# A change to a kernel

A Trainium2 kernel in raw Bass. Each change is traced through the code before it is run; then its result is given, and at the end why.

## The inputs

From the reference program:

~~~python
kernel_name = 'mk_perceiver_d2_seqx_r4_7ed8b7'
~~~

The reference program's inputs, by name, type and shape:

~~~text
x: float32 [16, 64, 256]
ctx_768: float32 [16, 1601, 192]
mask_BxS_bf1: bool [16, 64]
mask_BxS2_bf1: bool [16, 1601]
L0_xattn_Wq: float32 [256, 256]
L0_xattn_bq: float32 [256]
L0_xattn_Wk: float32 [192, 256]
L0_xattn_bk: float32 [256]
L0_xattn_Wv: float32 [192, 256]
L0_xattn_bv: float32 [256]
L0_xattn_Wo: float32 [256, 256]
L0_xattn_bo: float32 [256]
L0_attn_Wh: float32 [256, 256]
L0_attn_bh: float32 [256]
L0_attn_Wq: float32 [256, 256]
L0_attn_bq: float32 [256]
L0_attn_Wk: float32 [256, 256]
L0_attn_bk: float32 [256]
L0_attn_Wv: float32 [256, 256]
L0_attn_bv: float32 [256]
L0_attn_beta: float32 [256]
L0_attn_ln_w: float32 [256]
L0_attn_ln_b: float32 [256]
L0_attn_Wo: float32 [256, 256]
L0_attn_bo: float32 [256]
L0_ffn_gate_w: float32 [16, 256]
L0_ffn_w_gate: float32 [16, 256, 128]
L0_ffn_w_up: float32 [16, 256, 128]
L0_ffn_w_down: float32 [16, 128, 256]
L0_ffn_ws_gate: float32 [256, 128]
L0_ffn_ws_up: float32 [256, 128]
L0_ffn_ws_down: float32 [128, 256]
L1_xattn_Wq: float32 [256, 128]
L1_xattn_Wk: float32 [192, 128]
L1_xattn_Wv: float32 [192, 256]
L1_xattn_W_film_in: float32 [256, 512]
L1_xattn_b_film_in: float32 [512]
L1_xattn_W_film_out: float32 [256, 512]
L1_xattn_b_film_out: float32 [512]
L1_xattn_g_norm_in: float32 [256]
L1_xattn_b_norm_in: float32 [256]
L1_xattn_g_norm_out: float32 [256]
L1_xattn_b_norm_out: float32 [256]
L1_xattn_g_ffn: float32 [256]
L1_xattn_b_ffn: float32 [256]
L1_xattn_W1: float32 [256, 1024]
L1_xattn_b1: float32 [1024]
L1_xattn_W2: float32 [1024, 256]
L1_xattn_b2: float32 [256]
L1_xattn_log_dt: float32 [256]
L1_xattn_A_re: float32 [256, 64]
L1_xattn_A_im: float32 [256, 64]
L1_xattn_C_re: float32 [256, 64]
L1_xattn_C_im: float32 [256, 64]
L1_xattn_D_skip: float32 [256]
L1_xattn_mod_gate: float32 []
L1_attn_q_w: float32 [256, 256]
L1_attn_k_w: float32 [256, 256]
L1_attn_v_w: float32 [256, 256]
L1_attn_w1: float32 [32, 256]
L1_attn_w2: float32 [1024, 32]
L1_attn_conv_w: float32 [1024, 3]
L1_attn_bt_w: float32 [32, 256]
L1_attn_bt_b: float32 [32]
L1_attn_o_w: float32 [256, 512]
L1_attn_omega: float32 [1, 1, 1, 2]
L1_attn_phi: float32 [1, 1, 1, 2]
L1_ffn_gate_w: float32 [256, 8]
L1_ffn_w1: float32 [8, 256, 1024]
L1_ffn_w2: float32 [8, 1024, 256]
~~~

## The kernel

This version passes the check below. Parts that the changes do not touch are left out, as marked.

~~~python
from contextlib import ExitStack
import concourse.bass as bass
from concourse import mybir
ALU = mybir.AluOpType
ACT = mybir.ActivationFunctionType
AX = mybir.AxisListType
F32 = mybir.dt.float32
U32 = mybir.dt.uint32
U8 = mybir.dt.uint8
ds = bass.ds
P = 128
B, T, D = 16, 64, 256
TILES = B * T // P
KD = D // P
C, CH = 192, 96
NK = 1601
KC = -(-NK // P)
# ... lines 18 to 23 left out
class Core:
    def __init__(self, nc, ctx, ins):
        self.nc, self.ctx, self.ins = nc, ctx, ins
        self.x = ctx.enter_context(nc.sbuf_tensor("x_resident", [P, TILES, D], F32))
        self.ident = ctx.enter_context(nc.sbuf_tensor("ident", [P, P], F32))
# ... lines 29 to 37 left out
        for sem, value in waits:
# ... lines 39 to 41 left out
    def sem(self, name):
        return self.ctx.enter_context(self.nc.semaphore(name))
    def stage(self, build):
        with ExitStack() as stack:
            taken = []
            def sem(name):
                taken.append(stack.enter_context(self.nc.semaphore(name)))
                return taken[-1]
# ... lines 50 to 52 left out
            with self.nc.Block() as block:
                @block.gpsimd
                def _(pool):
                    first = 0
                    for n in range(1, len(numbers) + 1):
                        if n == len(numbers) or numbers[n] != numbers[n - 1] + 1:
                            pool.sem_clear(range(numbers[first], numbers[n - 1] + 1))
                            first = n
class Chain:
    def __init__(self, sem, eng, base=0):
        self.sem, self.eng, self.base, self.n = sem, eng, base, 0
# ... lines 64 to 70 left out
    def link(self, ins):
        self.step(ins)
        self.wait()
class LayerNorm:
    def __init__(self, core, stack, name, transposed=True, source=None, affine=None):
        self.core, self.name = core, name
        self.source, self.affine = source or core.x, affine
        nc = core.nc
        sb = lambda n, s: stack.enter_context(nc.sbuf_tensor(f"{name}_ln_{n}", s, F32))
        self.stats = sb("stats", [P, TILES, 6])
        self.mv = sb("mean_var", [P, TILES, 2])
# ... lines 82 to 106 left out
    def tensor(self, pe):
        for g in range(TILES // 2):
            pe.wait_ge(self.xn_ready, 2 * g + 2)
            for k in range(KD):
                for u in range(2):
                    last = self.core.nc.tensor.transpose(
# ... lines 113 to 159 left out
def cross_attention(core):
    nc, ins, ps, flat = core.nc, core.ins, core.psum, core.flat
    DH, PAIRS = 16, 8
    with ExitStack() as stack:
        sb = lambda n, s: stack.enter_context(nc.sbuf_tensor(f"xa_{n}", s, F32))
        sem = lambda n: core.sem(f"xa_{n}")
# ... lines 166 to 176 left out
        prob = sb("prob", [P, 2, NK])
        probT = sb("probT", [P, KC, P])
# ... lines 179 to 191 left out
        t_ps, t_act, t_dve = sem("probs_turned"), sem("probT_by_act"), sem("probT_by_dve")
# ... lines 193 to 386 left out
def linear_attention(core):
    nc, ins, ps = core.nc, core.ins, core.psum
    PAIRS = TILES // 2
    with ExitStack() as stack:
        sb = lambda n, s: stack.enter_context(nc.sbuf_tensor(f"la_{n}", s, F32))
        sem = lambda n: core.sem(f"la_{n}")
# ... lines 393 to 404 left out
        stats, mv, std = sb("stats", [P, 2, 6]), sb("mv", [P, 2, 2]), sb("std", [P, 2])
# ... lines 406 to 550 left out
def experts_top2(core):
    nc, ins, ps = core.nc, core.ins, core.psum
    E, M, SCALE = 16, 128, 2.5
    with ExitStack() as stack:
        sb = lambda n, s, t=F32: stack.enter_context(nc.sbuf_tensor(f"m2_{n}", s, t))
        sem = lambda n: core.sem(f"m2_{n}")
# ... lines 557 to 561 left out
        top, at = sb("top", [P, TILES, 8]), sb("at", [P, TILES, 8], U32)
# ... lines 563 to 646 left out
        def _(dve):
# ... lines 648 to 669 left out
            def turn(j, slot, e):
# ... lines 671 to 674 left out
                for g in range(4):
                    dve.wait_ge(y_ps, 4 * j + g + 1)
                    for t in (2 * g, 2 * g + 1):
                        w = route[:, ds(e, 1), t] if not isinstance(e, int) else route[:, e:e + 1, t]
                        last = v.scalar_tensor_tensor(core.x[:, t, :], ps[:, 4 + g, (t % 2) * D:(t % 2 + 1) * D],
# ... lines 680 to 693 left out
        self.core = core
# ... lines 695 to 780 left out
        sb = lambda n, s: stack.enter_context(nc.sbuf_tensor(f"powers_{n}", s, F32))
# ... lines 782 to 813 left out
def topk_attention(core, xn, cT, ln):
    nc, ins, ps, flat = core.nc, core.ins, core.psum, core.flat
    H, DH, PAIRS, TOP = 4, 32, 2, 32
    MASKED, TAKEN = 1e30, -3e38
    with ExitStack() as stack:
        sb = lambda n, s, t=F32: stack.enter_context(nc.sbuf_tensor(f"tk_{n}", s, t))
        sem = lambda n: core.sem(f"tk_{n}")
        wq, wkT = sb("wq", [P, KD, P]), sb("wkT", [P, C])
        qT = sb("qT", [P, TILES * P])
        qw = sb("qw", [CH, 2, H, TILES * P])
# ... lines 824 to 827 left out
        s, left = sb("scores", [P, 2, NK]), sb("left", [P, 2, NK])
# ... lines 829 to 841 left out
        t_ps, t_sb, c_ps, cs_ready, f_ps, f_sb = sem("attn_turned"), sem("attnT_ready"), sem("c_in_psum"), sem("c_scaled"), sem("c_folded"), sem("folded_ready")
# ... lines 843 to 868 left out
        def _(pool):
# ... lines 870 to 877 left out
            with pool.Fori(0, TILES) as i:
# ... lines 879 to 884 left out
                nc.gpsimd.tensor_copy(tmt[:], tmask[:, ds(2 * i, 2)]).then_inc(tmt_ready, 1)
                for u in range(4):
                    pool.wait_ge(e_done, 4 * i + u + 1)
                    nc.gpsimd.tensor_tensor(e_all[:], e_all[:], e_left[:], ALU.subtract).then_inc(a_ready, 1)
# ... lines 889 to 896 left out
        def _(pe):
# ... lines 898 to 926 left out
            def weigh(i, h, g):
# ... lines 928 to 931 left out
                for c in (KC - 1, *range(KC - 1)):
                    mm = nc.tensor.transpose(flat[0:width(c), TCOL + c * P:TCOL + (c + 1) * P],
                                             e_all[:, c * P:c * P + width(c)], core.ident[:])
                    if c in (KC - 1, KC - 2):
                        mm.then_inc(t_ps, 1)
# ... lines 937 to 957 left out
        def _(act):
# ... lines 959 to 964 left out
            for n in range(2):
                for h in range(H):
                    for c in range(2):
                        act.wait_ge(qw_ps, g + 1)
                        nc.scalar.activation(qw[:, c, h, n * 512:(n + 1) * 512], ps[0:CH, g % 4, :], ACT.Copy).then_inc(qw_sb, 1)
                        g += 1
            with act.Fori(0, TILES) as i:
                def bring(u):
# ... lines 973 to 977 left out
                    nc.scalar.activation(s[:, u % 2, :], flat[:, 0:NK], ACT.Copy).then_inc(s_sb, 1)
                def exps(u):
                    n, one = 4 * i + u, slice(u % 2, u % 2 + 1)
                    act.wait_ge(picked, n + 1)
                    act.wait_ge(t_ps, 2 * n)
# ... lines 983 to 987 left out
                    nc.scalar.activation(e_left[:], left[:, u % 2, :], ACT.Exp, bias=nmax[:, one]).then_inc(e_done, 1)
                def rest(u):
                    n = 4 * i + u
                    act.wait_ge(t_ps, 2 * n + 1)
                    nc.scalar.activation(aT[0:KLAST, KC - 1, :], ps[0:KLAST, 7, 0:P], ACT.Copy).then_inc(t_sb, 1)
                    act.wait_ge(t_ps, 2 * n + 2)
                    nc.scalar.activation(aT[:, 0:KC - 1, :].rearrange("p a b -> p (a b)"),
                                         flat[:, TCOL:TCOL + (KC - 1) * P], ACT.Copy).then_inc(t_sb, 1)
                    act.wait_ge(c_ps, n + 1)
                    act.wait_ge(scale_ready, n + 1)
                    nc.scalar.activation(cs[:], flat[:, CCOL:CCOL + C], ACT.Copy, scale=scale[:, u % 2:u % 2 + 1]).then_inc(cs_ready, 1)
                    act.wait_ge(f_ps, n + 1)
                    nc.scalar.activation(part[:, u % 2, :, ds((2 * i + u // 2) * T, T)],
                                         ps[0:CH, 4, 0:2 * T].rearrange("p (c t) -> p c t", c=2), ACT.Copy).then_inc(f_sb, 1)
# ... lines 1002 to 1012 left out
        def _(dve):
            ln.vector(dve)
            with dve.Fori(0, TILES) as i:
                for u in range(4):
# ... lines 1017 to 1019 left out
                    for r in range(TOP // 8):
                        best = top[:, u % 2, 8 * r:8 * r + 8]
                        src = s[:, u % 2, :] if r == 0 else left[:, u % 2, :]
# ... lines 1023 to 1030 left out
            nc.vector.tensor_tensor(cT[:], part[:, 0], part[:, 1], ALU.add).then_inc(c_done, 1)
def filtered_ffn(core, xn, cT, kernel):
    nc, ins, ps = core.nc, core.ins, core.psum
    HID = 1024
    NT = TILES * P
    with ExitStack() as stack:
        sb = lambda n, s: stack.enter_context(nc.sbuf_tensor(f"ff_{n}", s, F32))
        sem = lambda n: core.sem(f"ff_{n}")
# ... lines 1039 to 1050 left out
        with ExitStack() as inner:
# ... lines 1052 to 1054 left out
            def _(sp):
                for dst, n in ((params, "params"), (gate, None), (wv, "wv"), (wf, "film"), (film_bias, "film_bias"),
                               (w1, "w1"), (w2, "w2"), (b1, "b1"), (b2, "b2")):
                    src = ins["ff_" + n] if n else ins["ff_gate"].broadcast_to([P, 1])
                    sp.dma_start(dst[:], src).then_inc(w_loaded, 16)
# ... lines 1060 to 1084 left out
            def _(act):
                ln.scalar(act)
                for n in range(2):
                    for m in range(KD):
                        act.wait_ge(ct_ps, 2 * n + m + 1)
                        nc.scalar.activation(ct[:, m, n * 512:(n + 1) * 512], ps[:, 4 + 2 * n + m, :],
                                             ACT.Copy).then_inc(ct_sb, 1)
# ... lines 1092 to 1129 left out
        with ExitStack() as inner:
            block = inner.enter_context(nc.Block())
            @block.tensor
            def _(pe):
                pe.wait_ge(y_ready, 2)
                for g in range(TILES // 2):
                    for u in range(2):
                        for k in range(KD):
                            mm = nc.tensor.transpose(ps[:, g, (2 * u + k) * P:(2 * u + k + 1) * P],
                                                     y[:, k, (2 * g + u) * P:(2 * g + u + 1) * P], core.ident[:])
# ... lines 1140 to 1203 left out
def filtered_cross_attention(core):
    nc = core.nc
    with ExitStack() as stack:
        ln = LayerNorm(core, stack, "tk")
        cT = stack.enter_context(nc.sbuf_tensor("cT", [CH, 2, TILES * P], F32))
        topk_attention(core, ln.xn, cT, ln)
        filtered_ffn(core, ln.xn, cT, core.filter.kernel)
def path_attention(core):
    nc, ins, ps, flat = core.nc, core.ins, core.psum, core.flat
    G, NT = 4, TILES * P
    LEVELS = (2, 4, 8, 16, 32)
    with ExitStack() as stack:
        sb = lambda n, s: stack.enter_context(nc.sbuf_tensor(f"pa_{n}", s, F32))
        sem = lambda n: core.sem(f"pa_{n}")
        w, wb, q, k = (sb(n, [P, G, NT]) for n in ("w", "wb", "q", "k"))
        v2 = sb("v2", [P, B, P])
        wo = sb("wo", [P, KD, 2, D])
# ... lines 1221 to 1230 stand in the diff
        with ExitStack() as inner:
            ln = LayerNorm(core, inner, "pa")
            isb = lambda n, s: inner.enter_context(nc.sbuf_tensor(f"pa_{n}", s, F32))
            w1, w2 = isb("w1", [P, KD, 32]), isb("w2", [32, 2, G, P])
            w32 = isb("w32", [32, NT])
# ... lines 1236 to 1248 left out
            SLABS = [("k", k), ("q", q), ("beta", wb)]
            @block.sync
            def _(sp):
                for dst, n in ((w1, "w1"), (w2, "w2"), (conv, "conv"), (bb, "beta_bias"), (wv, "wv"), (wo, "wo")):
                    sp.dma_start(dst[:], ins["pa_" + n]).then_inc(w_loaded, 16)
# ... lines 1254 to 1256 left out
                    sp.dma_start(wsm[:, m % 2], ins["pa_" + SLABS[m // G][0]][m % G]).then_inc(slab_loaded[m % 2], 16)
            @block.gpsimd
            def _(pool):
                c = Chain(chained, pool)
                g = nc.gpsimd
# ... lines 1262 to 1272 stand in the diff
                    select(causal[rows, :], [[-1, T]], 0, 1, -1e30)
                def same_blocks(s, o):
                    c.link(g.memset(o, 1.0))
                    select(o, [[-s, P // s], [0, s]], 0, 1, 0.0)
                    select(o, [[s, P // s], [0, s]], s - 1, -1, 0.0)
# ... lines 1278 to 1293 stand in the diff
                same_blocks(16, blocks[:])
                g.memset(same[:], 0.0).then_inc(masks, 1)
            @block.tensor
            def _(pe):
# ... lines 1298 to 1334 left out
                for b in range(B):
# ... lines 1336 to 1345 left out
            def _(act):
                ln.scalar(act)
                for n in range(2):
                    act.wait_ge(l_ps, n + 1)
                    nc.scalar.activation(w32[:, n * 512:(n + 1) * 512], ps[0:32, 4 + n, :], ACT.Copy).then_inc(l_sb, 1)
                act.wait_ge(w_loaded, 6 * 16)
                m = 0
                for g in range(G):
                    for a in range(2):
                        for n in range(2):
                            act.wait_ge(r_ps, 4 * g + 2 * a + n + 1)
                            act.wait_ge(c_done, 2 * g)
                            nc.scalar.activation(raw[:, a, n * 512:(n + 1) * 512], ps[:, 2 * a + n, :],
                                                 ACT.Copy).then_inc(r_sb, 1)
                    for _ in range(3):
                        kind, dst = SLABS[m // G]
                        for n in range(2):
                            act.wait_ge(p_ps, 2 * m + n + 1)
                            o = dst[:, m % G, n * 512:(n + 1) * 512]
                            if kind == "beta":
                                nc.scalar.activation(o, ps[:, 6 + n, :], ACT.Sigmoid, bias=bb[:, m % G:m % G + 1]).then_inc(p_sb, 1)
                            else:
                                nc.scalar.activation(o, ps[:, 6 + n, :], ACT.Copy).then_inc(p_sb, 1)
# ... lines 1369 to 1375 left out
                for n in range(4):
                    act.wait_ge(v_ps, n + 1)
                    nc.scalar.activation(v2[:, 4 * n:4 * n + 4, :].rearrange("p b c -> p (b c)"), ps[:, n, :],
                                         ACT.Copy).then_inc(v_sb, 1)
            @block.vector
            def _(dve):
# ... lines 1382 to 1384 left out
                sixteens = core.ident[:].rearrange("p (a b c) -> p b a c", b=2, c=16)
                for r in range(2):
                    c.step(v.reduce_sum(pair_mask[:, r:r + 1], sixteens[:, r], AX.XY))
                by = lambda a: a.rearrange("p (b t) -> p b t", b=B)
                for g in range(G):
                    dve.wait_ge(r_sb, 4 * g + 4)
                    dve.wait_ge(n_used, g)
                    for a in range(2):
                        src, o = by(raw[:, a, :]), by(ab[:, a, :])
                        c.link(v.tensor_scalar(o, src, conv[:, a, g, 2:3], None, ALU.mult))
                        c.link(v.scalar_tensor_tensor(o[:, :, 1:T], src[:, :, 0:T - 1], conv[:, a, g, 1:2], o[:, :, 1:T],
                                                      ALU.mult, ALU.add))
                        v.scalar_tensor_tensor(o[:, :, 2:T], src[:, :, 0:T - 2], conv[:, a, g, 0:1], o[:, :, 2:T],
                                               ALU.mult, ALU.add).then_inc(c_done, 1)
                    dve.wait_ge(s_done, g + 1)
                    wide = lambda a: a.unsqueeze(1).broadcast_to([P, B, T])
# ... lines 1401 to 1406 left out
                    c.link(v.reciprocal(ab[:, 0, :], ab[:, 0, :]))
                    v.tensor_tensor(wg, wg, ab[:, 0, :], ALU.mult).then_inc(n_used, 1)
                dve.wait_ge(p_sb, 24)
                dve.wait_ge(n_used, G)
# ... lines 1411 to 1424 stand in the diff
        o = sb("o", [P, 16, 16])
# ... lines 1426 to 1436 stand in the diff
            ("logits_in_psum", "logits_ready", "max_step", "shifted", "exp_done", "sum_step", "den_ready"))
        pt_ps, pt_sb, o_ps, o_sb, ot_ps, ot_sb, y_ps, y_done = (sem(n) for n in
            ("prob_turned", "probT_ready", "o_in_psum", "o_ready", "o_turned", "oT_ready", "y_in_psum", "y_done"))
        NL = len(LEVELS)
        NI = NL - 1
        half = (slice(0, T), slice(T, P))
        with ExitStack() as inner:
            block = inner.enter_context(nc.Block())
            four = lambda m: m.unsqueeze(1).broadcast_to([P, 4, m.shape[-1]])
            strip = lambda j: slice(32 * j, 32 * j + 32)
            pairs = lambda m: m.rearrange("p (r c) -> p r c", r=2).unsqueeze(1).broadcast_to([P, 4, 2, T])
# ... lines 1448 to 1475 stand in the diff
                                pool.wait_ge(x_ps, G * (NI * b + n - 2) + g + 1)
                            g_.tensor_tensor(split(cT[:, n % 2, g]), both(mt[:, g]), pairs(levelT[:, n, :]), ALU.mult
                                             ).then_inc(level_ready, 1)
                        if n == 1:
                            if not first:
                                pool.wait_ge(log_ps, G * b)
                            for r in range(2):
                                g_.tensor_tensor(qt[:, :, r, :], q[:, :, cols],
                                                 pair_mask[:, r:r + 1].unsqueeze(2).broadcast_to([P, G, T]), ALU.mult
                                                 ).then_inc(qk_ready, 1)
                            g_.tensor_copy(kt[:], k[:, :, cols]).then_inc(qk_ready, 1)
                    g_.tensor_copy(vt[:], v2[:, ds(b, 1), :].rearrange("p a c -> p (a c)")).then_inc(vt_ready, 1)
                batch(0, True)
                with pool.Fori(1, B) as b:
                    batch(b, False)
# ... lines 1491 to 1517 stand in the diff
                def weigh(b):
                    pe.wait_ge(pt_sb, 2 * b + 2)
# ... lines 1520 to 1580 stand in the diff
                        pe.wait_ge(level_ready, G * (NL * b + NL - 1) + g + 1)
                        pe.wait_ge(first_sb, G * b + g + 1)
                        for j in range(4):
# ... lines 1584 to 1604 stand in the diff
                pe.wait_ge(ot_sb, KD * B)
                for t in range(TILES):
                    for c in range(KD):
                        for r in range(2):
                            mm = mmul(ps[:, t, 0:D], oT[:, c, r, t * P:(t + 1) * P],
                                      wo[:, c, r, :], start=(c + r == 0), stop=(c + r == 2))
                    mm.then_inc(y_ps, 1)
            @block.scalar
            def _(act):
# ... lines 1614 to 1621 stand in the diff
                    a.activation(prob[:], prob[:], ACT.Exp, bias=core.zero[:]).then_inc(e_done, 1)
# ... lines 1623 to 1656 stand in the diff
                    for g in range(G):
# ... lines 1658 to 1664 stand in the diff
                batch(B - 1, False, True)
                exponentials(B - 1)
                probs_turned(B - 1)
                out_turned(B - 1)
            @block.vector
            def _(dve):
                v = nc.vector
# ... lines 1672 to 1678 stand in the diff
                    v.tensor_reduce(mx[:], prob[:], AX.X, ALU.max).then_inc(max_step, 1)
                    dve.wait_ge(max_step, b + 1)
                    v.tensor_tensor(prob[:], prob[:], mx[:].unsqueeze(2).broadcast_to([P, 16, T]), ALU.subtract).then_inc(shifted, 1)
                def sums(b):
                    dve.wait_ge(e_done, b + 1)
                    v.tensor_reduce(den[:], prob[:], AX.X, ALU.add).then_inc(sum_step, 1)
                    dve.wait_ge(sum_step, b + 1)
                    v.reciprocal(den[:], den[:]).then_inc(den_ready, 1)
                def divide(b):
# ... lines 1688 to 1730 stand in the diff
                for step in (log_out, shift, sums, divide):
                    step(B - 1)
                for t in range(TILES):
                    dve.wait_ge(y_ps, t + 1)
                    v.tensor_tensor(core.x[:, t, :], ps[:, t, 0:D], core.x[:, t, :],
                                    ALU.add).then_inc(y_done, 1)
def expert_choice(core):
    nc, ins, ps = core.nc, core.ins, core.psum
    E, HID, CAP = 8, 1024, 16
    J, SLOTS = HID // P, B * CAP
    NT, PER = TILES * P, SLOTS // TILES
    with ExitStack() as stack:
        sb = lambda n, s, t=F32: stack.enter_context(nc.sbuf_tensor(f"ec_{n}", s, t))
        sem = lambda n: core.sem(f"ec_{n}")
# ... lines 1745 to 1750 left out
        top = sb("top", [E, B, 8])
# ... lines 1752 to 1761 left out
        pt_ps, pt_sb, slot_ready, st_ps, hot_ready, weighted = (sem(n) for n in ("p_turned", "pT_ready", "slots_ready", "slots_turned", "hot_ready", "hot_weighted"))
# ... lines 1763 to 1766 left out
        def _(sp):
            def load(e, s):
                sp.dma_start(w1[:, s], ins["ec_w1"][ds(e, 1)].rearrange("a p k n -> p (a k) n")).then_inc(e_loaded[s], 16)
                sp.dma_start(w2[:, s], ins["ec_w2"][ds(e, 1)].rearrange("a p j n -> p (a j) n")).then_inc(e_loaded[s], 16)
# ... lines 1771 to 1787 left out
        def _(pe):
            mmul = nc.tensor.matmul
# ... lines 1790 to 1792 left out
            for t in range(TILES):
                for k in range(KD):
                    mm = mmul(ps[:, 4, t * E:(t + 1) * E], ln.xnT[:, k, t * P:(t + 1) * P], wg[:, k, :],
# ... lines 1796 to 1798 left out
            for t in range(TILES):
                mm = nc.tensor.transpose(ps[0:E, 5 + t // 4, (t % 4) * P:(t % 4 + 1) * P], p[:, t, :], core.ident[:])
            mm.then_inc(pt_ps, 1)
            pe.wait_ge(slot_ready, 1)
            for t in range(TILES):
                mm = nc.tensor.transpose(ps[:, 7, t * E:(t + 1) * E], cum[:, t * P:(t + 1) * P], core.ident[0:E, 0:E])
# ... lines 1805 to 1854 left out
        def _(act):
# ... lines 1856 to 1859 left out
            for n in range(2):
                nc.scalar.activation(pT[:, n * 512:(n + 1) * 512], ps[0:E, 5 + n, :], ACT.Copy).then_inc(pt_sb, 1)
            for t in range(TILES):
                act.wait_ge(xin_ps, t + 1)
                nc.scalar.activation(xin[:, :, :, t * PER:(t + 1) * PER],
                                     ps[:, t % 4, :].rearrange("p (k e n) -> p k e n", k=KD, e=E), ACT.Copy).then_inc(xin_sb, 1)
# ... lines 1866 to 1871 left out
            for t in range(TILES):
                for n in range(2):
# ... lines 1874 to 1876 left out
                    nc.scalar.activation(hotT[:, t % 2, 4 * n:4 * n + 4, :].rearrange("p e n -> p (e n)"),
                                         ps[:, 2 * (t % 2) + n, :], ACT.Copy).then_inc(ht_sb, 1)
        @block.vector
        def _(dve):
# ... lines 1881 to 1884 left out
            logits = ps[:, 4, 0:TILES * E].rearrange("p (t e) -> p t e", e=E)
            c.link(v.tensor_reduce(red[:], logits, AX.X, ALU.max))
            v.tensor_tensor(p[:], logits, by_expert(red[:]), ALU.subtract).then_inc(shifted, 1)
# ... lines 1888 to 1891 left out
            dve.wait_ge(pt_sb, 2)
# ... lines 1893 to 1909 left out
            with dve.Fori(0, E) as e:
                for m in range(2):
                    dve.wait_ge(y_ps, 2 * e + m + 1)
                    v.tensor_copy(y[:, ds(e, 1), m, :].rearrange("p a n -> p (a n)"), ps[:, 4 + m, 0:D]).then_inc(y_sb, 1)
# ... lines 1914 to 1918 left out
        core = Core(nc, ctx, ins)
        start(core)
        core.filter = None
# ... lines 1922 to 1936 left out
def laid_out(i, np):
# ... lines 1938 to 1941 left out
    def half(a):
# ... lines 1943 to 2008 left out
def kernel(**inputs):
# ... lines 2010 to 2014 left out
    for name, a in laid_out({k: np.asarray(v) for k, v in inputs.items()}, np).items():
        a = np.ascontiguousarray(a)
        arrays[f"in_{name}"] = a
        ins[name] = nc.dram_tensor(f"in_{name}", a.shape, mybir.dt.from_np(a.dtype), kind="ExternalInput").ap()
# ... lines 2019 to 2023 left out
~~~

## The check

Each version is built for the chip and then run in the instruction-level simulator with its race detector on. The run must end, and the outputs must be finite and agree with the reference within bounds. A version can fail by a data race, a semaphore race, a deadlock, NaN or inf, wrong values, a read of memory that it has not written, or a refusal by the build. The simulator fills memory that was never written with NaN and refuses most reads of bytes that still belong to an earlier tile. The race detector takes semaphore waits and drains, with what follows from them, as order. Queue order serves between TensorE's matmuls and transposes, except in the row-tile case below; on another engine it does not order a compute instruction's write after an earlier compute instruction's read, whatever the distance. It also counts as data races, when nothing orders them, two engines on one PSUM bank and 32-partition quadrant, reads included; two matmuls from different row tiles of one tiling mode into one bank and quadrant; and two Pool instructions in which different Q7 cores both read or both write the same 16 partitions, the cores being counted from each operand's start partition. A wait on an engine's compute instruction covers its earlier compute instructions. Most reads of SBUF or PSUM bytes last written under another tensor's name are refused, padding included.

## Change 1, to the kernel above

~~~diff
--- before.py
+++ after.py
@@ -1221,10 +1221,9 @@
         upper, mincl = sb("upper", [P, P]), sb("minus_upper_incl", [P, P])
         same = sb("same_block", [P, P])
         levelT = sb("levelT", [P, len(LEVELS), P])
-        first, firstT = sb("minus_first", [P, P]), sb("minus_firstT", [P, P])
+        below_pair, firstT = sb("minus_first", [P, P]), sb("minus_firstT", [P, P])
         below, causal = sb("below", [P, T]), sb("causal", [P, T])
-        upper_c, first_c, firstT_c, ident_c = (sb(n, [P, T]) for n in
-            ("upper_compact", "minus_first_compact", "minus_firstT_compact", "ident_compact"))
+        upper_c, mincl_c = sb("upper_compact", [P, T]), sb("minus_upper_incl_compact", [P, T])
         pair_mask = sb("pair_mask", [P, 2])
         masks, chained = sem("masks"), sem("mask_step")
         proj_done = sem("projected")
@@ -1262,11 +1261,11 @@
                 select = lambda o, pattern, base, cm, fill, op=ALU.is_ge: c.link(g.affine_select(
                     out=o, in_=o, compare_op=op, fill=fill, base=base, pattern=pattern, channel_multiplier=cm))
                 c.step(g.memset(eps[:], 1e-6))
-                for o, value in ((upper, 1.0), (mincl, -1.0), (below, 1.0), (causal, 0.0), (first, 1.0)):
+                for o, value in ((upper, 1.0), (mincl, -1.0), (below, 1.0), (causal, 0.0), (below_pair, 1.0)):
                     c.link(g.memset(o[:], value))
                 select(upper[:], [[1, P]], -1, -1, 0.0)
                 select(mincl[:], [[1, P]], 0, -1, 0.0)
-                select(first[:], [[-1, P]], -1, 1, 0.0)
+                select(below_pair[:], [[-1, P]], -1, 1, 0.0)
                 for h in range(2):
                     rows = slice(T * h, T * h + T)
                     select(below[rows, :], [[-1, T]], -1, 1, 0.0)
@@ -1278,16 +1277,15 @@
                 same_blocks(2, same[:])
                 c.link(g.tensor_tensor(firstT[:], same[:], upper[:], ALU.mult))
                 c.link(g.tensor_scalar(firstT[:], firstT[:], -1.0, None, ALU.mult))
-                c.link(g.tensor_tensor(first[:], same[:], first[:], ALU.mult))
-                c.link(g.tensor_scalar(first[:], first[:], -1.0, None, ALU.mult))
+                c.link(g.tensor_tensor(below_pair[:], same[:], below_pair[:], ALU.mult))
+                c.link(g.tensor_scalar(below_pair[:], below_pair[:], -1.0, None, ALU.mult))
                 for n, s in enumerate(LEVELS):
                     m = levelT[:, n, :]
                     same_blocks(2 * s, m)
                     c.link(g.tensor_tensor(m, m, same[:], ALU.subtract))
                     c.link(g.tensor_tensor(same[:], m, same[:], ALU.add))
                     c.link(g.tensor_tensor(m, m, upper[:], ALU.mult))
-                c.link(g.tensor_tensor(mincl[:], mincl[:], same[:], ALU.mult))
-                for compact, full in ((upper_c, upper), (first_c, first), (firstT_c, firstT), (ident_c, core.ident)):
+                for compact, full in ((upper_c, upper), (mincl_c, mincl)):
                     for h in range(2):
                         rows = slice(T * h, T * h + T)
                         c.link(g.tensor_copy(compact[rows, :], full[rows, rows]))
@@ -1411,14 +1409,14 @@
                 v.scalar_tensor_tensor(wb[:], wb[:], 2.0, w[:], ALU.mult, ALU.mult).then_inc(b_done, 1)
         mt = sb("mt", [P, G, 4, T])
         cT = sb("cT", [P, 2, G, 4, P])
-        inv, invT, x = sb("inv", [P, G, 4, T]), sb("invT", [P, G, 4, T]), sb("x", [P, G, 4, T])
-        invT_bd, x_bd = sb("invT_bd", [P, G, 4, 2, T]), sb("x_bd", [P, G, 4, 2, T])
-        moving = sb("moving", [P, 4, G, T])
+        inv, invT, x = (sb(n, [P, G, 4, P]) for n in ("inv", "invT", "x"))
+        moving = sb("moving", [P, 2, G, 2, T])
         wt, wbt, qt = (sb(n, [P, G, 2, T]) for n in ("wt", "wbt", "qt"))
         kt, vt = sb("kt", [P, G, T]), sb("vt", [P, P])
         rhs, sol = sb("rhs", [P, G, 4, T]), sb("sol", [P, G, 4, T])
         y, z = sb("y", [P, G, 4, T]), sb("z", [P, G, 4, T])
-        qwn = sb("qwn", [P, G, 4, P])
+        qw = sb("qw", [P, G, 4, T])
+        qwn = sb("qwn", [P, G, 4, 2, T])
         prob = sb("prob", [P, 16, T])
         mx, den = sb("mx", [P, 16]), sb("den", [P, 16])
         probT = sb("probT", [P, 8, P])
@@ -1426,11 +1424,11 @@
         oT = sb("oT", [P, KD, 2, NT])
         zeroed, moving_ready, w_bd, qk_ready, vt_ready = (sem(n) for n in
             ("zeroed", "moving_ready", "w_block_diagonal", "qk_ready", "vt_ready"))
-        m_ps, m_sb, inv_step, start_sb, bd_start = (sem(n) for n in
-            ("m_in_psum", "m_ready", "inv_step", "start_ready", "bd_start_ready"))
-        qr_ps, qr_sb, level_ready = sem("qw_rhs_in_psum"), sem("qw_rhs_ready"), sem("level_ready")
-        x_ps, x_sb, bd_by_act, t_ps, inv_sb, t_done = (sem(n) for n in
-            ("x_in_psum", "x_ready", "bd_by_act", "inv_in_psum", "inv_ready", "inv_update_done"))
+        mq_ps, mq_sb, mr_ps, mr_sb, qwn_sb = (sem(n) for n in
+            ("mt_qw_in_psum", "mt_qw_ready", "m_rhs_in_psum", "m_rhs_ready", "qwn_ready"))
+        inv_step, start_sb, level_ready = sem("inv_step"), sem("start_ready"), sem("level_ready")
+        x_ps, x_sb, t_ps, inv_sb, t_done = (sem(n) for n in
+            ("x_in_psum", "x_ready", "inv_in_psum", "inv_ready", "inv_update_done"))
         first_ps, first_sb, z_ps, z_sb, w_ps, sol_sb = (sem(n) for n in
             ("first_in_psum", "first_ready", "z_in_psum", "z_ready", "second_in_psum", "sol_ready"))
         log_ps, log_sb, max_step, shifted, e_done, sum_step, den_ready = (sem(n) for n in
@@ -1448,28 +1446,29 @@
             both = lambda m: m.unsqueeze(2).broadcast_to([P, 4, 2, T])
             split = lambda m: m.rearrange("p j (r c) -> p j r c", r=2)
             lo = lambda n: ps[:, n, 0:4 * T].rearrange("p (j c) -> p j c", j=4)
-            hi = lambda n: ps[:, n, 4 * T:8 * T].rearrange("p (j c) -> p j c", j=4)
+            bank = lambda n: ps[:, n, :].rearrange("p (j c) -> p j c", j=4)
+            kind = lambda n, a: ps[:, n, :].rearrange("p (j a c) -> p a j c", j=4, a=2)[:, a]
             @block.gpsimd
             def _(pool):
                 g_ = nc.gpsimd
-                g_.memset(invT_bd[:], 0.0).then_inc(zeroed, 1)
-                g_.memset(x_bd[:], 0.0).then_inc(zeroed, 1)
+                g_.memset(qwn[:], 0.0).then_inc(zeroed, 1)
                 def batch(b, first):
                     cols = ds(b * T, T)
                     pool.wait_ge(moving_ready, b + 1)
-                    for n, dst in enumerate((wt, wbt)):
+                    for dst, src in ((wt, moving[:, 1, :, 0, :]), (wbt, moving[:, 0, :, 0, :])):
                         for r in range(2):
-                            g_.tensor_tensor(dst[:, :, r, :], moving[:, n],
+                            g_.tensor_tensor(dst[:, :, r, :], src,
                                              pair_mask[:, r:r + 1].unsqueeze(2).broadcast_to([P, G, T]), ALU.mult
                                              ).then_inc(w_bd, 1)
                     for g in range(G):
-                        pool.wait_ge(m_sb, 2 * (G * b + g + 1))
-                        g_.tensor_tensor(inv[:, g], inv[:, g], four(ident_c[:]), ALU.add)
-                        g_.tensor_tensor(invT[:, g], mt[:, g], four(firstT_c[:]), ALU.mult).then_inc(inv_step, 1)
+                        pool.wait_ge(mq_sb, 2 * (G * b + g) + 1)
+                        g_.tensor_tensor(split(invT[:, g]), both(mt[:, g]), pairs(firstT[:]), ALU.mult).then_inc(inv_step, 1)
                         g_.tensor_tensor(split(cT[:, 0, g]), both(mt[:, g]), pairs(levelT[:, 0, :]), ALU.mult
                                          ).then_inc(level_ready, 1)
                         pool.wait_ge(inv_step, G * b + g + 1)
-                        g_.tensor_tensor(invT[:, g], invT[:, g], four(ident_c[:]), ALU.add).then_inc(start_sb, 1)
+                        g_.tensor_tensor(invT[:, g], invT[:, g], four(core.ident[:]), ALU.add)
+                        pool.wait_ge(mr_sb, 2 * (G * b + g) + 1)
+                        g_.tensor_tensor(inv[:, g], inv[:, g], four(core.ident[:]), ALU.add).then_inc(start_sb, 1)
                     for n in range(1, NL):
                         for g in range(G):
                             if n >= 2:
@@ -1491,27 +1490,30 @@
             @block.tensor
             def _(pe):
                 mmul = nc.tensor.matmul
-                def strips(at, left, right, done=None):
+                def strips(at, left, right, done):
                     for g in range(G):
                         for j in range(4):
-                            mm = mmul(ps[:, j, at + g * T:at + (g + 1) * T],
-                                      left[strip(j), g, :, :].rearrange("p a t -> p (a t)"), moving[strip(j), right, g, :],
-                                      start=True, stop=True)
-                            if g == G - 1 and done:
+                            mm = mmul(ps[:, at + j, g * P:(g + 1) * P],
+                                      left[strip(j), g, :, :].rearrange("p a t -> p (a t)"),
+                                      moving[strip(j), right, g, :, :].rearrange("p a t -> p (a t)"), start=True, stop=True)
+                            if g == G - 1:
                                 mm.then_inc(done, 1)
-                def logits(b):
+                def logits(b, last=False):
                     pe.wait_ge(qk_ready, 3 * b + 3)
                     pe.wait_ge(sol_sb, G * b + G)
+                    pe.wait_ge(qwn_sb, b + 1)
                     for g in range(G):
+                        if not last:
+                            pe.wait_ge(mq_sb, 2 * (G * (b + 1) + g + 1))
                         for j in range(4):
-                            at = ps[:, 4 + g, j * T:(j + 1) * T]
+                            at = ps[:, g, j * T:(j + 1) * T]
                             mmul(at, qt[strip(g), j, :, :].rearrange("p a t -> p (a t)"), kt[strip(g), j, :], start=True, stop=False)
-                            mm = mmul(at, qwn[:, g, j, :], sol[:, g, j, :], start=False, stop=True)
+                            mm = mmul(at, qwn[:, g, j].rearrange("p a t -> p (a t)"), sol[:, g, j, :], start=False, stop=True)
                         mm.then_inc(log_ps, 1)
                 def turn_probs(b):
                     pe.wait_ge(e_done, b + 1)
                     for c in range(8):
-                        mm = nc.tensor.transpose(ps[:, 6 + c // 4, (c % 4) * P:(c % 4 + 1) * P],
+                        mm = nc.tensor.transpose(ps[:, 2 + c // 4, (c % 4) * P:(c % 4 + 1) * P],
                                                  prob[:, 2 * c:2 * c + 2, :].rearrange("p a j -> p (a j)"), core.ident[:])
                         if c % 4 == 3:
                             mm.then_inc(pt_ps, 1)
@@ -1520,61 +1522,63 @@
                     pe.wait_ge(vt_ready, b + 1)
                     for c in range(8):
                         for e in range(2):
-                            mm = mmul(ps[:, 6 + e, c * 16:(c + 1) * 16], probT[T * e:T * e + T, c, :],
+                            mm = mmul(ps[:, 2 + e, c * 16:(c + 1) * 16], probT[T * e:T * e + T, c, :],
                                       vt[T * e:T * e + T, c * 16:(c + 1) * 16], start=True, stop=True)
                     mm.then_inc(o_ps, 1)
                 def turn_out(b):
                     pe.wait_ge(o_sb, 2 * b + 2)
                     for c in range(KD):
-                        mm = nc.tensor.transpose(ps[:, 6, c * P:(c + 1) * P],
+                        mm = nc.tensor.transpose(ps[:, 3, c * P:(c + 1) * P],
                                                  o[:, 8 * c:8 * c + 8, :].rearrange("p a j -> p (a j)"), core.ident[:])
                     mm.then_inc(ot_ps, 1)
                 def batch(b, first):
                     pe.wait_ge(moving_ready, b + 1)
                     pe.wait_ge(w_bd, 4 * b + 4)
-                    strips(0, wt, 1)
-                    strips(4 * T, wbt, 0, m_ps)
+                    strips(0, wt, 0, mq_ps)
+                    if not first:
+                        pe.wait_ge(sol_sb, G * b)
+                    strips(4, wbt, 1, mr_ps)
                     if not first:
                         logits(b - 1)
-                    pe.wait_ge(m_sb, 2 * (G * b + G))
-                    strips(0, wt, 2)
-                    strips(4 * T, wbt, 3, qr_ps)
                     for n in range(NI):
                         for g in range(G):
                             pe.wait_ge(level_ready, G * (NL * b + n) + g + 1)
                             if n == 0:
-                                pe.wait_ge(qr_sb, 2 * (G * b + g + 1))
                                 pe.wait_ge(start_sb, G * b + g + 1)
+                                if first:
+                                    pe.wait_ge(mq_sb, 2 * (g + 1))
+                                else:
+                                    pe.wait_ge(log_sb, G * (b - 1) + g + 1)
                             else:
                                 pe.wait_ge(inv_sb, (NI - 1) * G * b + G * (n - 1) + g + 1)
+                                if not first and g == 2 and n < 3:
+                                    pe.wait_ge((pt_sb, o_sb)[n - 1], 2 * b)
+                                if not first and g == 3 and n == 3:
+                                    pe.wait_ge(ot_sb, KD * b)
                             for j in range(4):
-                                mm = mmul(ps[:, g, j * T:(j + 1) * T], cT[:, n % 2, g, j, :], inv[:, g, j, :],
+                                mm = mmul(ps[:, g, j * P:(j + 1) * P], cT[:, n % 2, g, j, :], inv[:, g, j, :],
                                           start=True, stop=True)
                             mm.then_inc(x_ps, 1)
                         for g in range(G):
-                            c, s = 4 + g % 2, G * (NI * b + n) + g
+                            c, s = 4 + 2 * (g % 2), G * (NI * b + n) + g
                             pe.wait_ge(x_sb, s + 1)
-                            pe.wait_ge(bd_by_act, s + 1)
-                            if n == 0:
-                                pe.wait_ge(bd_start, G * b + g + 1)
-                                if not first and g == 0:
-                                    pe.wait_ge(log_sb, G * b)
                             if n or g >= 2:
                                 pe.wait_ge(t_done, s - 1)
+                            elif g == 0:
+                                pe.wait_ge(mr_sb, 2 * G * (b + 1))
                             if n < NI - 1:
                                 for j in range(4):
-                                    mmul(ps[:, c, j * T:(j + 1) * T], invT_bd[:, g, j].rearrange("p a t -> p (a t)"),
-                                         x[:, g, j, :], start=True, stop=True)
+                                    mmul(ps[:, c, j * P:(j + 1) * P], invT[:, g, j, :], x[:, g, j, :], start=True, stop=True)
                             for j in range(4):
-                                mm = mmul(ps[:, c, (4 + j) * T:(5 + j) * T], x_bd[:, g, j].rearrange("p a t -> p (a t)"),
-                                          invT[:, g, j, :], start=True, stop=True)
+                                mm = mmul(ps[:, c + 1, j * P:(j + 1) * P], x[:, g, j, :], invT[:, g, j, :],
+                                          start=True, stop=True)
                             mm.then_inc(t_ps, 1)
                         if not first:
                             (turn_probs, weigh, turn_out, lambda _: None)[n](b - 1)
                     for g in range(G):
                         pe.wait_ge(t_done, G * (NI * b + NI - 1) + g + 1)
                         for j in range(4):
-                            mm = mmul(ps[:, g, j * T:(j + 1) * T], invT_bd[:, g, j].rearrange("p a t -> p (a t)"),
+                            mm = mmul(ps[:, g, j * T:(j + 1) * T], invT[:, g, j, :],
                                       rhs[:, g, j, :], start=True, stop=True)
                         mm.then_inc(first_ps, 1)
                     for g in range(G):
@@ -1584,21 +1588,17 @@
                             mm = mmul(ps[:, g, (4 + j) * T:(5 + j) * T], cT[:, (NL - 1) % 2, g, j, :], y[:, g, j, :],
                                       start=True, stop=True)
                         mm.then_inc(z_ps, 1)
-                    if not first:
-                        pe.wait_ge(ot_sb, KD * b)
                     for g in range(G):
                         pe.wait_ge(z_sb, G * b + g + 1)
-                        if g >= 2:
-                            pe.wait_ge(sol_sb, G * b + g - 1)
                         for j in range(4):
-                            mm = mmul(ps[:, 4 + g % 2, j * T:(j + 1) * T], invT_bd[:, g, j].rearrange("p a t -> p (a t)"),
+                            mm = mmul(ps[:, 4 + g, j * T:(j + 1) * T], invT[:, g, j, :],
                                       z[:, g, j, :], start=True, stop=True)
                         mm.then_inc(w_ps, 1)
-                pe.wait_ge(zeroed, 2)
+                pe.wait_ge(zeroed, 1)
                 batch(0, True)
                 with pe.Fori(1, B) as b:
                     batch(b, False)
-                logits(B - 1)
+                logits(B - 1, last=True)
                 turn_probs(B - 1)
                 weigh(B - 1)
                 turn_out(B - 1)
@@ -1614,8 +1614,8 @@
                 a = nc.scalar
                 flatter = lambda m: m.rearrange("p j c -> p (j c)")
                 def move(b):
-                    for n, src in enumerate((w, wb, q, k)):
-                        mv = a.activation(moving[:, n], src[:, :, ds(b * T, T)], ACT.Copy)
+                    for n, src in enumerate((wb, q, w, k)):
+                        mv = a.activation(moving[:, n // 2, :, n % 2, :], src[:, :, ds(b * T, T)], ACT.Copy)
                     mv.then_inc(moving_ready, 1)
                 def exponentials(b):
                     act.wait_ge(shifted, b + 1)
@@ -1623,34 +1623,30 @@
                 def probs_turned(b):
                     for c in range(2):
                         act.wait_ge(pt_ps, 2 * b + c + 1)
-                        a.activation(flatter(probT[:, 4 * c:4 * c + 4, :]), ps[:, 6 + c, :], ACT.Copy).then_inc(pt_sb, 1)
+                        a.activation(flatter(probT[:, 4 * c:4 * c + 4, :]), ps[:, 2 + c, :], ACT.Copy).then_inc(pt_sb, 1)
                 def out_turned(b):
                     act.wait_ge(ot_ps, b + 1)
                     for c in range(KD):
                         a.activation(oT[:, c, :, ds(b * T, T)],
-                                     ps[:, 6, c * P:(c + 1) * P].rearrange("p (r i) -> p r i", r=2),
+                                     ps[:, 3, c * P:(c + 1) * P].rearrange("p (r i) -> p r i", r=2),
                                      ACT.Copy).then_inc(ot_sb, 1)
                 def batch(b, first, last):
                     for n in range(NI):
                         for g in range(G):
-                            if n == 0:
-                                act.wait_ge(start_sb, G * b + g + 1)
-                            else:
-                                act.wait_ge(t_done, G * (NI * b + n - 1) + g + 1)
-                            a.activation(invT_bd[half[1], g, :, 1, :], invT[half[1], g], ACT.Copy).then_inc(bd_by_act, 1)
                             act.wait_ge(x_ps, G * (NI * b + n) + g + 1)
-                            if n < NI - 1:
-                                a.activation(flatter(x[:, g]), ps[:, g, 0:4 * T], ACT.Copy)
+                            a.activation(flatter(x[:, g]), ps[:, g, :], ACT.Copy).then_inc(x_sb, 1)
+                        if n == 0:
+                            if not first:
+                                act.wait_ge(log_ps, G * b)
+                            act.wait_ge(mq_sb, 2 * G * (b + 1))
                             for r in range(2):
-                                mv = a.activation(x_bd[half[r], g, :, r, :], lo(g)[half[r]], ACT.Copy)
-                            mv.then_inc(x_sb, 1)
+                                mv = a.activation(qwn[half[r], :, :, r, :], qw[half[r]], ACT.Copy)
+                            mv.then_inc(qwn_sb, 1)
                         if n == 1 and not last:
-                            act.wait_ge(qr_ps, G * b + G)
+                            act.wait_ge(mr_ps, G * b + G)
                             move(b + 1)
-                        if not first and n < 2:
-                            (exponentials, probs_turned)[n](b - 1)
-                    if not first:
-                        out_turned(b - 1)
+                        if not first and n < 3:
+                            (exponentials, probs_turned, out_turned)[n](b - 1)
                     for g in range(G):
                         act.wait_ge(first_ps, G * b + g + 1)
                         a.activation(flatter(y[:, g]), ps[:, g, 0:4 * T], ACT.Copy).then_inc(first_sb, 1)
@@ -1658,7 +1654,7 @@
                         act.wait_ge(z_ps, G * b + g + 1)
                         a.activation(flatter(z[:, g]), ps[:, g, 4 * T:8 * T], ACT.Copy).then_inc(z_sb, 1)
                 move(0)
-                act.wait_ge(zeroed, 2)
+                act.wait_ge(zeroed, 1)
                 batch(0, True, False)
                 with act.Fori(1, B - 1) as b:
                     batch(b, False, False)
@@ -1672,7 +1668,7 @@
                 def log_out(b):
                     for g in range(G):
                         dve.wait_ge(log_ps, G * b + g + 1)
-                        v.scalar_tensor_tensor(prob[:, 4 * g:4 * g + 4, :], lo(4 + g), 0.25, four(causal[:]),
+                        v.scalar_tensor_tensor(prob[:, 4 * g:4 * g + 4, :], lo(g), 0.25, four(causal[:]),
                                                ALU.mult, ALU.add).then_inc(log_sb, 1)
                 def shift(b):
                     dve.wait_ge(log_sb, G * b + G)
@@ -1688,43 +1684,33 @@
                     dve.wait_ge(den_ready, b + 1)
                     dve.wait_ge(o_ps, b + 1)
                     for e in range(2):
-                        v.tensor_tensor(o[:, e::2, :], ps[:, 6 + e, 0:P].rearrange("p (h c) -> p h c", h=8),
+                        v.tensor_tensor(o[:, e::2, :], ps[:, 2 + e, 0:P].rearrange("p (h c) -> p h c", h=8),
                                         den[:, e::2].unsqueeze(2).broadcast_to([P, 8, 16]), ALU.mult).then_inc(o_sb, 1)
                 def batch(b, first):
                     for g in range(G):
-                        dve.wait_ge(m_ps, G * b + g + 1)
-                        v.tensor_tensor(mt[:, g], lo(g), four(upper_c[:]), ALU.mult).then_inc(m_sb, 1)
-                        v.tensor_tensor(inv[:, g], hi(g), four(first_c[:]), ALU.mult).then_inc(m_sb, 1)
+                        dve.wait_ge(mq_ps, G * b + g + 1)
+                        v.tensor_tensor(mt[:, g], kind(g, 0), four(upper_c[:]), ALU.mult).then_inc(mq_sb, 1)
+                        v.tensor_tensor(qw[:, g], kind(g, 1), four(mincl_c[:]), ALU.mult).then_inc(mq_sb, 1)
+                    for g in range(G):
+                        dve.wait_ge(mr_ps, G * b + g + 1)
+                        v.tensor_tensor(split(inv[:, g]), both(kind(4 + g, 0)), pairs(below_pair[:]), ALU.mult).then_inc(mr_sb, 1)
+                        v.tensor_tensor(rhs[:, g], kind(4 + g, 1), four(below[:]), ALU.mult).then_inc(mr_sb, 1)
                     if not first:
                         log_out(b - 1)
-                    for g in range(G):
-                        dve.wait_ge(qr_ps, G * b + g + 1)
-                        v.tensor_tensor(split(qwn[:, g]), both(lo(g)), pairs(mincl[:]), ALU.mult).then_inc(qr_sb, 1)
-                        v.tensor_tensor(rhs[:, g], hi(g), four(below[:]), ALU.mult).then_inc(qr_sb, 1)
-                    if not first:
                         shift(b - 1)
-                    for g in range(G):
-                        dve.wait_ge(start_sb, G * b + g + 1)
-                        v.tensor_copy(invT_bd[half[0], g, :, 0, :], invT[half[0], g]).then_inc(bd_start, 1)
                     for n in range(NI):
                         for g in range(G):
-                            c = 4 + g % 2
+                            c = 4 + 2 * (g % 2)
                             dve.wait_ge(t_ps, G * (NI * b + n) + g + 1)
                             if n < NI - 1:
-                                v.tensor_tensor(inv[:, g], inv[:, g], lo(c), ALU.subtract).then_inc(inv_sb, 1)
-                                v.tensor_tensor(invT[:, g], invT[:, g], hi(c), ALU.subtract)
-                            else:
-                                v.tensor_tensor(invT_bd[half[1], g, :, 1, :], invT_bd[half[1], g, :, 1, :], hi(c)[half[1]],
-                                                ALU.subtract)
-                            v.tensor_tensor(invT_bd[half[0], g, :, 0, :], invT_bd[half[0], g, :, 0, :], hi(c)[half[0]],
-                                            ALU.subtract).then_inc(t_done, 1)
-                        if not first and n in (0, 2):
-                            (sums if n == 0 else divide)(b - 1)
+                                v.tensor_tensor(inv[:, g], inv[:, g], bank(c), ALU.subtract).then_inc(inv_sb, 1)
+                            v.tensor_tensor(invT[:, g], invT[:, g], bank(c + 1), ALU.subtract).then_inc(t_done, 1)
+                        if not first and n < 2:
+                            (sums, divide)[n](b - 1)
                     for g in range(G):
                         dve.wait_ge(first_sb, G * b + g + 1)
                         dve.wait_ge(w_ps, G * b + g + 1)
-                        v.tensor_tensor(sol[:, g], y[:, g], lo(4 + g % 2), ALU.subtract).then_inc(sol_sb, 1)
-                dve.wait_ge(zeroed, 2)
+                        v.tensor_tensor(sol[:, g], y[:, g], lo(4 + g), ALU.subtract).then_inc(sol_sb, 1)
                 batch(0, True)
                 with dve.Fori(1, B) as b:
                     batch(b, False)
~~~

### Trace

1. The diff in order.
- Masks: `first` becomes `below_pair`. `first_c`, `firstT_c` and `ident_c` go, `mincl_c` comes, and mincl is no longer multiplied by `same`.
- Buffers: `inv`, `invT`, `x` become [P,G,4,P]. `invT_bd`, `x_bd` go. `moving` becomes [P,2,G,2,T]. `qw` is new and `qwn` is split in two halves.
- Semaphores: `mq_*`, `mr_*`, `qwn_sb` replace `m_*`, `qr_*`, `bd_*`.
- Pool: zeroes `qwn`, takes w and wb from the new `moving`, builds `invT`, adds the identity.
- TensorE: `strips` fill banks 0-3 and 4-7. Logits move to banks 0-3, turned probabilities and outputs to banks 2 and 3, inverse updates to bank pairs 4/5 and 6/7.
- ScalarE: new `move`, one x copy per g, `qwn` copies at n=0, `out_turned` at n=2.
- VectorE: new masking reads, full-width updates, `divide` at n=1.

2. Masks. Are the mincl columns right without the product by `same`? `mincl_c[rows] = mincl[rows, rows]` takes only the two 64-wide diagonal blocks. The old product left exactly those. `below_pair` and `firstT` are still multiplied by the pair mask and by -1. The values agree.

3. Space. `inv`, `invT`, `x` grow 4096 bytes each per partition (12288), and `qw` adds 4096. `invT_bd` and `x_bd` release 8192 each (16384). `moving` and `qwn` keep their size, and two compact masks fewer release 512. The total falls by 512 bytes.

4. `moving` layout. `enumerate((wb, q, w, k))` with `moving[:, n // 2, :, n % 2, :]` puts wb,q in half 0 and w,k in half 1. Pool reads w as `moving[:, 1, :, 0, :]` and wb as `moving[:, 0, :, 0, :]`, matching. `strips(0, wt, 0, mq_ps)` gives w×(wb,q) and `strips(4, wbt, 1, mr_ps)` gives wb×(w,k). Each output is 4·128 = 512 fp32 columns in all, one bank per strip. Strip j writes bank `at + j`, so no two row tiles of that mode share a bank.

5. Batch 0 start. mq_ps reaches 4, and VectorE raises mq_sb to 8. mr_ps reaches 4, mr_sb 8. Pool at g waits mq_sb ≥ 2g+1 (mt written) and mr_sb ≥ 2g+1 (inv written) before adding identity. Is the `invT` add covered by start_sb? It precedes the incrementing instruction on Pool, and the check counts a wait as covering earlier ones. All operands start at partition 0, so the Q7 core shares coincide.

6. Batch 0 levels. At n=0 TensorE waits level_ready, start_sb and `mq_sb, 2 * (g + 1)`, so bank g is no longer read. ScalarE copies x (x_sb). Updates: g=0 uses banks 4,5 after mr_sb ≥ 8, g=1 uses 6,7, and g=2 waits t_done ≥ 1, freeing 4,5. At n=1, g=0 (s=4) waits t_done ≥ 3 and inv_sb ≥ 1. Are VectorE's writes of `invT[:, g]` complete before the next use? t_done of the previous level for that g is index s-4, below s-1. At n=3 `inv` is not updated, so inv_sb rises 12 per batch, which is (NI-1)·G. The counts match.

7. `qwn` in batch 0. ScalarE after n=0 waits mq_sb ≥ 8, with zeroed ≥ 1 before. It writes the block-diagonal halves and qwn_sb is 1. `move(1)` follows mr_ps ≥ 4. Can VectorE overwrite `qw` in batch 1 before that copy finishes? Batch 1's mq_ps follows `moving_ready` ≥ 2, raised after the copy on ScalarE, so it is ordered.

8. Batch 0 end. `first` writes banks 0-3, z the same banks' upper halves, w banks 4-7. All reads by the other engines are covered by t_done, first_sb, z_sb and sol_sb.

9. Batch 1 front. TensorE strips banks 0-3, waits sol_sb ≥ 4, strips banks 4-7, then `logits(0)`: qk_ready ≥ 3, qwn_sb ≥ 1, mq_sb ≥ 2(4+g+1). VectorE's `log_out(0)` raises log_sb to 4 and `shift(0)` raises shifted. At n=0 TensorE waits `log_sb, G*(b-1)+g+1`, that is 1..4, all met. x_ps goes to 20.

10. Batch 1, end of n=0. ScalarE has copied x for all g, writes `qwn` after log_ps ≥ 4, then runs `exponentials(0)`; e_done is 1. TensorE runs `turn_probs(0)` after e_done ≥ 1 and writes banks 2 and 3; pt_ps is 2. No cycle so far.

11. Batch 1, n=1. Banks 2 and 3 hold turned probabilities, so who frees them before the x products? TensorE g=0 and g=1 proceed: x_ps goes to 21, 22. At g=2 it meets `pe.wait_ge((pt_sb, o_sb)[n - 1], 2 * b)`, which is pt_sb ≥ 2. pt_sb is raised only in `probs_turned`.

12. Where does ScalarE run it? In `batch`, the loop `for g in range(G): act.wait_ge(x_ps, G * (NI * b + n) + g + 1)` comes first, and only after it comes `(exponentials, probs_turned, out_turned)[n](b - 1)`. At b=1, n=1, g=2 the wait is x_ps ≥ 4·5+3 = 23. x_ps is 22 and its next increment stands behind TensorE's pt_sb ≥ 2. pt_sb is 0, and its increments stand behind ScalarE's x_ps ≥ 23 and 24. Each waits on the other.

13. Could something else break it? ScalarE takes its stream in order (the Trainium skill's TensorE page on queue depths calls ScalarE strict FIFO), and TensorE's matmul after the wait cannot run before it. No other instruction raises pt_sb, and no other matmul raises x_ps. The final `probs_turned(B - 1)` lies after the loop. So the cycle holds on every schedule.

14. The sister waits, for comparison. n=2, g=2 waits o_sb ≥ 2b: VectorE runs `divide` at the end of its n=1, after `weigh` at the end of TensorE's n=1. That has no cycle. n=3, g=3 waits ot_sb ≥ 2b: ScalarE's `out_turned` runs at the end of its n=2, after `turn_out` at the end of TensorE's n=2. That is also sound. Only the pt_sb wait stands one level ahead of its producer.

15. Weighing. Space, layout, masks and batch 0 orders close. No race was found before b=1, n=1, g=2, where the crossed waits pt_sb ≥ 2 and x_ps ≥ 23 cannot be met on any schedule. The forecast is a deadlock between TensorE and ScalarE in the first trip of the batch loop.

Verdict before the run: it deadlocks (chance of passing: 2 in 100).

### Result

The version deadlocked.

~~~text
DeadlockException: Deadlock detected!
simulate(): machine quiescent with 25 timeline(s) still parked — deadlock:
  Core 0: PE waits for ACT, ACT waits for PE.
  The program has branches, so an instruction said to be still to come may never run.
  Core 0: PE is stuck at I-6455 (Matmult, kernel.py:1559): pa_probT_ready (Sem148) is 0 and must be >= 2. ACT I-7044 (Activation, kernel.py:1626) would add 1, but comes 13 instructions after I-7013, where ACT is stuck; 5 more 
~~~

## Trying a fix

Step 12 found this cycle: I-6455 is TensorE's product held by pa_probT_ready at 0 below 2. I-7044 is the probs_turned copy, queued behind I-7013, the stuck x copy. The repair must run probs_turned before ScalarE's x waits of level 1; the bank guard stays.

~~~diff
--- before.py
+++ after.py
@@ -1646,6 +1646,9 @@
                             act.wait_ge(mr_ps, G * b + G)
                             move(b + 1)
-                        if not first and n < 3:
-                            (exponentials, probs_turned, out_turned)[n](b - 1)
+                        if not first and n == 0:
+                            exponentials(b - 1)
+                            probs_turned(b - 1)
+                        if not first and n == 2:
+                            out_turned(b - 1)
                     for g in range(G):
                         act.wait_ge(first_ps, G * b + g + 1)
~~~

At the end of level 0 ScalarE has raised every x_sb that TensorE needs to reach turn_probs, and e_done precedes the new pt_ps wait. So pt_sb reaches 2b without waiting for ScalarE's x copies of level 1. Counts, buffers and space stay the same. weigh still follows the copies, and the o_sb and ot_sb waits have producers one level earlier. The remaining risk is a race or wrong value that the deadlock hid in later levels; the printed waits show none. Chance of passing: 88 in 100.

The patched version passed the check.

The run confirms that the cycle of waits is gone and that no later fault fails the check; the patched version was not run on a chip. The patch cures the fault: the copies move ahead of ScalarE's `x_ps` waits of n=1, and every guard stays. TensorE issues `turn_probs` before the x products of n=1, so ScalarE's x copies of n=1 came after it already. The try's "must" is too strict: by the code, placing `probs_turned` between g=1 and g=2 of n=1 would also do (not run). That I-7013 is "the stuck x copy" is read from the code; the message gives no line for it.

## Why change 1 failed

The deciding rule is in the code: a wait cannot be met by an increment queued behind its own consequence. Before the change the turned probabilities had banks 6 and 7, which the x products in banks 0 to 3 never used, so those products needed no wait on their evacuation. The Trainium skill's TensorE page calls ScalarE's queue strict FIFO, so a chip would hang on the same waits (not run).

The trace in hindsight. Steps 11 and 12 decided it. The recount gives 4·(4·1+1)+2+1 = 23 for the x copy of g=2, and 16+4+2 = 22 raised so far. Step 3's sum also holds: 16384 bytes added, 16384 released, 512 fewer for masks. Step 14 holds in its comparison, since `divide` and `out_turned` each run in the level before the wait on them. Its last sentence is inexact: the `pt_sb` wait and its producer `probs_turned` both stand in n=1, the wait before the producer, not a level apart. The patched version passed, so no further fault in batch orders, masks or space fails the check.

To carry over. When a change moves a result into PSUM banks that a loop already uses and adds a wait for its evacuation, find where the evacuating engine issues that copy, and check that it does not first wait for products queued behind the new wait.
